# Prologue rework of the fused attention and MoE kernel: fourth weight-staging slot, extra PSUM banks for batch 0's QKV, per-part split semaphores, earlier late turns

A Trainium2 kernel in raw Bass, reviewed for correctness before it was run.

## The reference

~~~python
import numpy as np
import jax
import jax.numpy as jnp
def _softmax(x, axis=-1):
    return jax.nn.softmax(x, axis=axis)
def _gelu(x):
    return jax.nn.gelu(x, approximate=True)
def _silu(x):
    return jax.nn.silu(x)
def _sigmoid(x):
    return jax.nn.sigmoid(x)
def _layernorm(x, axis=-1, eps=1e-05):
    m = jnp.mean(x, axis=axis, keepdims=True)
    v = jnp.var(x, axis=axis, keepdims=True)
    return (x - m) / jnp.sqrt(v + eps)
def _scatter_add(tgt, idx, src, axis=0):
    return tgt.at[idx].add(src)
def _segment_sum(src, seg, n):
    return jax.ops.segment_sum(src, seg, n)
kernel_name = 'mk_seq_postln_d1_jaxref_r8_22b81a'
def setup_inputs(seed: int=0):
    np.random.seed(seed)
    _w = jnp.asarray
    def _L0_attn_setup():
        import jax, jax.numpy as jnp
        import numpy as np
        DIM = 512
        N_HEADS = 32
        N_KV_HEADS = 8
        HEAD_DIM = DIM // N_HEADS
        N_REP = N_HEADS // N_KV_HEADS
        ROPE_BASE = 500000.0
        B, S = (2, 256)
        def _rope_cos_sin(seq_len, head_dim):
            inv_freq = 1.0 / ROPE_BASE ** (jnp.arange(0, head_dim, 2, dtype=jnp.float32) / head_dim)
            t = jnp.arange(seq_len, dtype=jnp.float32)
            freqs = jnp.outer(t, inv_freq)
            return (jnp.cos(freqs), jnp.sin(freqs))
        def _apply_rope(x, cos, sin):
            half = x.shape[-1] // 2
            x1, x2 = (x[..., :half], x[..., half:])
            return jnp.concatenate([x1 * cos - x2 * sin, x2 * cos + x1 * sin], axis=-1)
        key = jax.random.key(seed)
        k1, k2, k3 = jax.random.split(key, 3)
        x = jax.random.normal(k1, (B, S, DIM), dtype=jnp.float32)
        qkv_out = (N_HEADS + 2 * N_KV_HEADS) * HEAD_DIM
        w_qkv = jax.random.normal(k2, (qkv_out, DIM), dtype=jnp.float32) * DIM ** (-0.5)
        w_o = jax.random.normal(k3, (DIM, DIM), dtype=jnp.float32) * DIM ** (-0.5)
        return {'x': x, 'w_qkv': w_qkv, 'w_o': w_o}
    _L0_attn_in = _L0_attn_setup()
    def _L0_ffn_setup():
        import jax, jax.numpy as jnp
        import numpy as np
        B, S, D, O, E, R = (4, 256, 512, 512, 8, 16)
        SCALING = 32.0 / 16.0
        MAX_THRESHOLD = 0.125
        key = jax.random.key(seed)
        ks = jax.random.split(key, 8)
        return {'x': jax.random.normal(ks[0], (B, S, D), jnp.float32), 'W_base': jax.random.normal(ks[1], (O, D), jnp.float32) * (1.0 / np.sqrt(D)), 'b_base': jax.random.normal(ks[2], (O,), jnp.float32) * 0.02, 'W_gate': jax.random.normal(ks[3], (E, D), jnp.float32) * (1.0 / np.sqrt(D)), 'W_thr': jax.random.normal(ks[4], (D,), jnp.float32) * (1.0 / np.sqrt(D)), 'b_thr': jax.random.normal(ks[5], (1,), jnp.float32) * 0.02, 'A_w': jax.random.normal(ks[6], (E, R, D), jnp.float32) * (1.0 / np.sqrt(D)), 'B_w': jax.random.normal(ks[7], (E, O, R), jnp.float32) * (1.0 / np.sqrt(R))}
    _L0_ffn_in = _L0_ffn_setup()
    _d = {'L0_attn_x': _L0_attn_in['x'], 'L0_attn_w_qkv': _L0_attn_in['w_qkv'], 'L0_attn_w_o': _L0_attn_in['w_o'], 'L0_ffn_W_base': _L0_ffn_in['W_base'], 'L0_ffn_b_base': _L0_ffn_in['b_base'], 'L0_ffn_W_gate': _L0_ffn_in['W_gate'], 'L0_ffn_W_thr': _L0_ffn_in['W_thr'], 'L0_ffn_b_thr': _L0_ffn_in['b_thr'], 'L0_ffn_A_w': _L0_ffn_in['A_w'], 'L0_ffn_B_w': _L0_ffn_in['B_w']}
    _x0 = _d['L0_attn_x']
    _d['L0_attn_x'] = jax.random.normal(jax.random.fold_in(jax.random.key(seed), 1), (4, 256, 512), dtype=_x0.dtype)
    del _x0
    return _d
def reference(L0_attn_x, L0_attn_w_qkv, L0_attn_w_o, L0_ffn_W_base, L0_ffn_b_base, L0_ffn_W_gate, L0_ffn_W_thr, L0_ffn_b_thr, L0_ffn_A_w, L0_ffn_B_w):
    def _L0_attn_ref(x, w_qkv, w_o):
        import jax, jax.numpy as jnp
        import numpy as np
        DIM = 512
        N_HEADS = 32
        N_KV_HEADS = 8
        HEAD_DIM = DIM // N_HEADS
        N_REP = N_HEADS // N_KV_HEADS
        ROPE_BASE = 500000.0
        B, S = (2, 256)
        def _rope_cos_sin(seq_len, head_dim):
            inv_freq = 1.0 / ROPE_BASE ** (jnp.arange(0, head_dim, 2, dtype=jnp.float32) / head_dim)
            t = jnp.arange(seq_len, dtype=jnp.float32)
            freqs = jnp.outer(t, inv_freq)
            return (jnp.cos(freqs), jnp.sin(freqs))
        def _apply_rope(x, cos, sin):
            half = x.shape[-1] // 2
            x1, x2 = (x[..., :half], x[..., half:])
            return jnp.concatenate([x1 * cos - x2 * sin, x2 * cos + x1 * sin], axis=-1)
        batch, seq_len, _ = x.shape
        qkv = jnp.einsum('bsd,od->bso', x, w_qkv)
        q_size = N_HEADS * HEAD_DIM
        kv_size = N_KV_HEADS * HEAD_DIM
        q = qkv[:, :, :q_size].reshape(batch, seq_len, N_HEADS, HEAD_DIM).transpose(0, 2, 1, 3)
        k = qkv[:, :, q_size:q_size + kv_size].reshape(batch, seq_len, N_KV_HEADS, HEAD_DIM).transpose(0, 2, 1, 3)
        v = qkv[:, :, q_size + kv_size:].reshape(batch, seq_len, N_KV_HEADS, HEAD_DIM).transpose(0, 2, 1, 3)
        cos, sin = _rope_cos_sin(seq_len, HEAD_DIM)
        cos = cos[None, None]
        sin = sin[None, None]
        q = _apply_rope(q, cos, sin)
        k = _apply_rope(k, cos, sin)
        k = jnp.repeat(k, N_REP, axis=1)
        v = jnp.repeat(v, N_REP, axis=1)
        scale = 1.0 / np.sqrt(HEAD_DIM).astype(np.float32)
        scores = jnp.einsum('bhqd,bhkd->bhqk', q, k) * scale
        causal = jnp.tril(jnp.ones((seq_len, seq_len), dtype=bool))
        scores = jnp.where(causal, scores, jnp.finfo(scores.dtype).min)
        attn = jax.nn.softmax(scores, axis=-1)
        out = jnp.einsum('bhqk,bhkd->bhqd', attn, v)
        out = out.transpose(0, 2, 1, 3).reshape(batch, seq_len, N_HEADS * HEAD_DIM)
        return jnp.einsum('bso,do->bsd', out, w_o)
    def _L0_ffn_ref(x, W_base, b_base, W_gate, W_thr, b_thr, A_w, B_w):
        import jax, jax.numpy as jnp
        import numpy as np
        B, S, D, O, E, R = (4, 256, 512, 512, 8, 16)
        SCALING = 32.0 / 16.0
        MAX_THRESHOLD = 0.125
        base = jnp.einsum('bsd,od->bso', x, W_base) + b_base
        xf = x.reshape(-1, D)
        gate = jax.nn.softmax(xf @ W_gate.T, axis=-1)
        thr = jax.nn.sigmoid(xf @ W_thr + b_thr[0]) * MAX_THRESHOLD
        adapted = gate - thr[:, None]
        selected = (adapted >= 0).astype(x.dtype)
        w = adapted * selected
        wsum = jnp.sum(w, axis=-1, keepdims=True)
        wsum = jnp.where(wsum == 0, jnp.ones_like(wsum), wsum)
        w = w / wsum
        h = jnp.einsum('nd,erd->ner', xf, A_w)
        moe = jnp.einsum('ner,ne,eor->no', h, w, B_w) * SCALING
        return base + moe.reshape(base.shape)
    x = L0_attn_x
    x = _layernorm(x + _L0_attn_ref(x, L0_attn_w_qkv, L0_attn_w_o), axis=-1)
    x = _layernorm(x + _L0_ffn_ref(x, L0_ffn_W_base, L0_ffn_b_base, L0_ffn_W_gate, L0_ffn_W_thr, L0_ffn_b_thr, L0_ffn_A_w, L0_ffn_B_w), axis=-1)
    return x
_drawn_inputs = setup_inputs
def setup_inputs(seed=0):
    import zlib
    import numpy as np
    out = dict(_drawn_inputs(seed))
    spreads = {}
    factors = {'L0_ffn_b_base': 5.53}
    for name, (base, spread) in spreads.items():
        noise = np.random.default_rng([zlib.crc32(name.encode()), seed]).standard_normal(out[name].shape)
        drawn = base * np.exp(spread * noise) if base else spread * noise
        out[name] = jnp.asarray(drawn.astype(out[name].dtype))
    for name, factor in factors.items():
        out[name] = (out[name] * factor).astype(out[name].dtype)
    return out
~~~

## The kernel before

This version passed the check below.

Parts that the change does not touch are left out, as marked.

~~~python
from contextlib import ExitStack
import math
import concourse.bass as bass
from concourse import mybir
F32 = mybir.dt.float32
F32R = mybir.dt.float32r
BF16 = mybir.dt.bfloat16
F16 = mybir.dt.float16
ALU = mybir.AluOpType
ACT = mybir.ActivationFunctionType
AX = mybir.AxisListType
P = 128
B, S, D = 4, 256, 512
NT = S // P
KC = D // P
G, R, DH = 8, 4, 16
H = G * R
QK = (R + 1) * P
QKV = QK + G * DH
E, LR = 8, 16
AG = E * LR + E + 2
EPS = 1e-5
SCALING = 2.0
MAX_THRESHOLD = 0.125
SCALE = 1.0 / math.sqrt(DH)
LIFT = math.log(1024.0) / SCALE
Q_PARTS = (0, 1, 0, 1, 2, 0)
K_PARTS = (0, 0, 1, 1, 0, 2)
ROWS = 16 * len(Q_PARTS)
VC = 3 * DH + 1
UNITS = B * G
PCOLS = R * S + R * P
MASKED = -1e37
WARM_UP = 80
V_RING = 3
LAG_ST, LAG_SPLIT, LAG_PV, LAG_GATHER = 6, 7, 8, 8
STEPS = UNITS + 2 * G + 2
def build(nc, xT, x, wqkv, wo, wb, ag, bw, bbase, bthr, tab, out):
    ctx = ExitStack()
    with ctx:
        def sb(name, shape, dt):
            return ctx.enter_context(nc.sbuf_tensor(name, shape, dt))
        def sem(name):
            return ctx.enter_context(nc.semaphore(name))
        raw = sb("raw", [P, 3, QKV], F32)
        wq_hi, wq_lo = (sb(n, [P, KC, QKV], F32R) for n in ("wq_hi", "wq_lo"))
        wo_hi, wo_lo = (sb(n, [P, KC, D], F32R) for n in ("wo_hi", "wo_lo"))
# ... lines 48 to 90 left out
        mask_b = sb("mask_b", [P, P], BF16)
        b_row = sb("b_row", [P, D], F32)
        b_thr = sb("b_thr", [P, 1], F32)
        tables = sb("tables", [P, 2, S], F32)
        half = sb("half", [P, NT], F32)
        score = [ctx.enter_context(nc.psum_tensor(f"score{i}", [P, 512], F32)) for i in range(2)]
        st_a = ctx.enter_context(nc.psum_tensor("st_a", [P, 1024], F32))
        st_b = ctx.enter_context(nc.psum_tensor("st_b", [P, 512], F32))
        o_ps = ctx.enter_context(nc.psum_tensor("o_ps", [P, 512], F32))
        acc = ctx.enter_context(nc.psum_tensor("acc", [P, 512], F32))
        turn_ps = ctx.enter_context(nc.psum_tensor("turn", [P, 512], F32))
        o_view = o_ps[:, 0:NT * R * VC].rearrange("p (n c) -> p n c", c=VC)
        raw_in = [sem(f"raw_in{i}") for i in range(3)]
        raw_hi = sem("raw_hi")
        raw_lo = sem("raw_lo")
        xT_in, x_in, small_in = sem("xT_in"), sem("x_in"), sem("small_in")
        xT_hi_done, xT_lo_done = sem("xT_hi_done"), sem("xT_lo_done")
        consts, ones = sem("consts"), sem("ones")
        acc_full, acc_free = sem("acc_full"), sem("acc_free")
        turn_full, turn_free = sem("turn_full"), sem("turn_free")
        swap_done, rope_done, rest_done = sem("swap_done"), sem("rope_done"), sem("rest_done")
        v_step = sem("v_step")
        part_done = sem("part_done")
        aug_in = [sem(f"aug_in{i}") for i in range(2)]
        max_in = [sem(f"max_in{i}") for i in range(2)]
        score_full, score_free = sem("score_full"), sem("score_free")
        st_full, exp_done, masked, p1_done = sem("st_full"), sem("exp_done"), sem("masked"), sem("p1_done")
        p2_dve, p2_pool = sem("p2_dve"), sem("p2_pool")
        pv_done, o_evac, o_scaled = sem("pv_done"), sem("o_evac"), sem("o_scaled")
        turn_hi = sem("turn_hi")
        stat_done, rstd_done, ln_done, yb_done = sem("stat_done"), sem("rstd_done"), sem("ln_done"), sem("yb_done")
        gate_act, gate_dve, hw_done = sem("gate_act"), sem("gate_dve"), sem("hw_done")
        dve_chain, pool_chain = sem("dve_chain"), sem("pool_chain")
        stored = [sem(f"stored{i}") for i in range(NT)]
        ACC, TURN = ("qkv", "wo", "adapt", "ffn"), ("max", "attnT", "yT", "hT")
        def qkv_steps(b):
            return {1: (-1, 1, 2), 2: (5, 7, 9), 3: (14, 15, 16)}[b]
        def tasks(j):
            todo = []
# ... lines 130 to 143 left out
            if j % 4 == 0 and 0 < j <= UNITS:
                todo.insert(0, ("max", (j - 1) // G, (j // 4 - 1) % 2))
            return todo
        def turns(j, late):
            now = [t for t in tasks(j) if t[0] in TURN]
            return [t for t in now if (t[0] + str(t[2]) in ("attnT0", "yT1", "hT1")) == late]
        def dense_of(j):
            return [t for t in tasks(j) if t[0] in ACC]
        prologue = [("qkv", 0, i) for i in range(3)]
        order = prologue + [t for j in range(-1, STEPS) for t in dense_of(j)]
        order += [t for j in range(STEPS) for late in (False, True) for t in turns(j, late)]
        def nth(task, kinds):
            return sum(t[0] in kinds for t in order[:order.index(task)])
        chunks = [(wqkv[:, k, :], QKV, wq_hi[:, k, :], wq_lo[:, k, :], 1.0) for k in range(KC)]
        chunks += [(wo[:, k, :], D, wo_hi[:, k, :], wo_lo[:, k, :], 1.0) for k in range(KC)]
        chunks += [(wb[:, k, :], D, wb_hi[:, k, :], wb_lo[:, k, :], 1.0) for k in range(KC)]
        chunks += [(ag, KC * AG, ag_hi[:, :, :].rearrange("p k n -> p (k n)"),
                    ag_lo[:, :, :].rearrange("p k n -> p (k n)"), 1.0)]
        chunks += [(bw, D, bw_hi[:, :], bw_lo[:, :], SCALING)]
        chunk_step = {n: 1 + (n - KC) for n in range(KC, len(chunks))}
        block = ctx.enter_context(nc.Block())
        @block.sync
        def _(sp):
            def load_chunk(n):
                if n >= 3:
                    sp.wait_ge(raw_lo, n - 2)
                sp.dma_start(raw[:, n % 3, 0:chunks[n][1]], chunks[n][0]).then_inc(raw_in[n % 3], 16)
            def load_xT(b):
                if b:
                    sp.wait_ge(xT_lo_done, b)
                sp.dma_start(xT_raw[:, :, :], xT[b]).then_inc(xT_in, 16)
            def fill_aug(b):
                i = b % 2
                if b >= 2:
                    sp.wait_ge(st_full, 2 * G * (b - 1))
                sp.wait_ge(part_done, 9 * (b + 1))
                for s in range(len(Q_PARTS)):
                    sp.dma_start(q_aug[i][16 * s:16 * s + 16, :, :],
                                 part[Q_PARTS[s]][:, 0:R, :]).then_inc(aug_in[i], 16)
                    sp.dma_start(k_aug[i][16 * s:16 * s + 16, :, :],
                                 part[K_PARTS[s]][:, R, :]).then_inc(aug_in[i], 16)
            def fill_max(b, half_):
                n = 2 * b + half_
                sp.wait_ge(turn_free, nth(("max", b, half_), TURN) + 1)
                for c in range(2):
                    for t in range(NT):
                        sp.dma_start(q_aug[b % 2][ROWS + c:ROWS + c + 1, 4 * R * half_:4 * R * (half_ + 1), t * P:(t + 1) * P],
                                     m_part[c][t * 4 * R:(t + 1) * 4 * R, :]).then_inc(max_in[n % 2], 16)
            load_xT(0)
            for n in range(3):
                load_chunk(n)
            sp.dma_start(tables[:, :, :], tab).then_inc(small_in, 16)
            sp.dma_start(b_row[:, :], bbase).then_inc(small_in, 16)
            sp.dma_start(b_thr[:, :], bthr).then_inc(small_in, 16)
            load_chunk(3)
            load_xT(1)
            fill_aug(0)
            for j in range(STEPS):
                for n in chunk_step:
                    if chunk_step[n] == j + 1:
                        load_chunk(n)
                for b in range(B):
                    if b > 1 and j == max(qkv_steps(b)[0] - 4, 0):
                        load_xT(b)
                    if j == G * b + 14:
                        if b:
                            sp.wait_ge(acc_free, nth(("wo", b - 1, 1), ACC) + 1)
                        sp.dma_start(x_tok[:, :, :], x[b]).then_inc(x_in, 16)
                for kind, b, t in tasks(j):
                    if kind == "max":
# ... lines 214 to 217 left out
                for kind, b, t in dense_of(j - 1):
                    if kind == "ffn":
                        sp.wait_ge(ln_done, 4 * b + 2 + t + 1)
                        sp.dma_start(out[b][:, t, :], s_buf[:, t, :]).then_inc(stored[t], 16)
            for t in range(NT):
                sp.wait_ge(stored[t], 16 * B)
        @block.tensor
        def _(pe):
            def take(task, kinds, full, free):
                n = nth(task, kinds)
                if n:
                    pe.wait_ge(free, n)
            def three(dst, a_hi, a_lo, b_hi, b_lo, first, last):
                pe.matmul(dst, a_hi, b_hi, start=first, stop=False)
                pe.matmul(dst, a_hi, b_lo, start=False, stop=False)
                return pe.matmul(dst, a_lo, b_hi, start=False, stop=last)
            def dense_quarter(task, q):
                kind, b, t = task
                if q == 0:
                    take(task, ACC, acc_full, acc_free)
                if kind == "qkv":
                    if q == 0 and t == 0:
                        pe.wait_ge(xT_hi_done, b + 1)
                        pe.wait_ge(xT_lo_done, b + 1)
                    if t < 2:
                        tile, ks, dst = 2 * t + q // 2, (2 * (q % 2), 2 * (q % 2) + 1), acc[:, (q // 2) * S:(q // 2 + 1) * S]
                    elif q < 2:
                        tile, ks, dst = R, (2 * q, 2 * q + 1), acc[:, 0:S]
                    if t < 2 or q < 2:
                        for k in ks:
                            if b == 0 and t == 0 and q < 2:
                                pe.wait_ge(raw_hi, k + 1)
                                pe.wait_ge(raw_lo, k + 1)
                            c = slice(tile * P, (tile + 1) * P)
                            last = three(dst, wq_hi[:, k, c], wq_lo[:, k, c], xT_hi[:, k, :], xT_lo[:, k, :],
                                         k == 0, k == KC - 1)
                    else:
                        for k in range(KC):
                            c = slice((q - 2) * P, (q - 1) * P)
                            last = three(acc[:, S + (q - 2) * P:S + (q - 1) * P], xT_hi[:, k, c], xT_lo[:, k, c],
                                         wq_hi[:, k, QK:QKV], wq_lo[:, k, QK:QKV], k == 0, k == KC - 1)
                elif kind == "adapt":
                    tt = q // 2
                    pe.wait_ge(turn_free, nth(("yT", b, tt), TURN) + 1)
                    for k in (2 * (q % 2), 2 * (q % 2) + 1):
                        if b == 0 and q == 0:
                            pe.wait_ge(raw_lo, 3 * KC + 1)
                        last = three(acc[:, tt * S:tt * S + AG], aT_hi[:, tt, k, :], aT_lo[:, tt, k, :],
                                     ag_hi[:, k, :], ag_lo[:, k, :], k == 0, k == KC - 1)
                else:
                    if q == 0:
                        pe.wait_ge(turn_free, nth(("attnT" if kind == "wo" else "yT", b, t), TURN) + 1)
                        if b == 0 and t == 0:
                            pe.wait_ge(raw_lo, 2 * KC if kind == "wo" else 3 * KC + 2)
                    hi, lo = (wo_hi, wo_lo) if kind == "wo" else (wb_hi, wb_lo)
                    last = three(acc[:, :], aT_hi[:, t, q, :], aT_lo[:, t, q, :], hi[:, q, :], lo[:, q, :],
                                 q == 0, q == KC - 1 and kind == "wo")
                    if kind == "ffn" and q == KC - 1:
                        pe.wait_ge(turn_free, nth(("hT", b, t), TURN) + 1)
                        last = three(acc[:, :], hT_hi[:, t, :], hT_lo[:, t, :], bw_hi[:, :], bw_lo[:, :], False, True)
                if q == 3:
                    last.then_inc(acc_full, 1)
            def scores(u, n):
                b, g = divmod(u, G)
                if g == 0 and n == 0:
                    pe.wait_ge(aug_in[b % 2], 16 * 12 * (b // 2 + 1))
                    if b == 0:
                        pe.wait_ge(consts, 3)
# ... lines 286 to 298 left out
            def scores_t(u, late):
# ... lines 300 to 305 left out
                if u:
                    pe.wait_ge(exp_done, 2 * u if late else 2 * u - 1)
                q, k = q_aug[b % 2], k_aug[b % 2]
                if late:
# ... lines 310 to 342 left out
            def turn_rows(task, src, ready, count):
# ... lines 344 to 347 left out
                last.then_inc(turn_full, 1)
            def turn(task):
                kind, b, t = task
                if kind == "max":
# ... lines 352 to 372 left out
            for j in range(STEPS):
# ... lines 374 to 381 left out
                if third:
                    values(j - LAG_PV)
                for task in turns(j, False):
                    turn(task)
                dense(j, 0)
                dense(j, 1)
                if first:
                    scores(j, 2)
                dense(j, 2)
                dense(j, 3)
                for task in turns(j, True):
                    turn(task)
        @block.scalar
        def _(act):
            def high(n):
                act.wait_ge(raw_in[n % 3], 16 * (n // 3 + 1))
                _, cols, hi, _, scale = chunks[n]
                act.activation(hi, raw[:, n % 3, 0:cols], ACT.Copy, scale=scale).then_inc(raw_hi, 1)
            def x_high(b):
                act.wait_ge(xT_in, 16 * (b + 1))
                if b:
                    act.wait_ge(acc_full, nth(("qkv", b - 1, 2), ACC) + 1)
                act.activation(xT_hi[:, :, :], xT_raw[:, :, :], ACT.Copy).then_inc(xT_hi_done, 1)
            def qkv(b, i):
                act.wait_ge(acc_full, nth(("qkv", b, i), ACC) + 1)
                n = 3 * b + i
                if n:
                    act.wait_ge(rope_done, n)
                w = 2 * S if i < 2 else S
                act.activation(swapped[0:64, 0:w], acc[64:128, 0:w], ACT.Copy).then_inc(swap_done, 1)
                act.activation(swapped[64:128, 0:w], acc[0:64, 0:w], ACT.Copy).then_inc(swap_done, 1)
                if i == 2:
                    if b >= V_RING:
                        act.wait_ge(pv_done, G * (b - V_RING + 1))
                    v = v_aug[:, b % V_RING, :, :, :]
                    src = acc[:, S:2 * S].rearrange("p (t g d) -> p t g d", t=NT, g=G)
                    act.activation(v[:, :, :, 0:DH], src, ACT.Copy).then_inc(v_step, 1)
            def v_second(b):
                act.wait_ge(acc_free, nth(("qkv", b, 2), ACC) + 1)
                act.activation(v_aug[:, b % V_RING, :, :, DH:2 * DH], v_rest[:, :, :, :], ACT.Copy).then_inc(v_step, 1)
            def exps(u, late):
                i = u % 2
                if not late:
# ... lines 425 to 427 left out
                    act.wait_ge(st_full, 2 * u + 1)
                    act.activation(prob[:, i, 0:R * S], st_a[:, :], ACT.Exp, scale=SCALE).then_inc(exp_done, 1)
                else:
                    act.wait_ge(st_full, 2 * u + 2)
                    act.activation(prob[:, i, R * S:PCOLS], st_b[:, :], ACT.Exp, scale=SCALE).then_inc(exp_done, 1)
            def first_part(u):
                i = u % 2
                act.wait_ge(masked, 2 * u + 2)
                if u >= 2:
                    act.wait_ge(pv_done, u - 1)
                act.activation(p1[:, i, :], prob[:, i, :], ACT.Copy).then_inc(p1_done, 1)
            def turned(task):
                kind, b, t = task
                act.wait_ge(turn_full, nth(task, TURN) + 1)
                if kind == "attnT" and b:
                    act.wait_ge(acc_full, nth(("ffn", b - 1, t), ACC) + 1)
                if kind == "yT":
                    act.wait_ge(acc_full, nth(("wo", b, t), ACC) + 1)
                act.activation(aT_hi[:, t, :, :].rearrange("p k q -> p (k q)"), turn_ps[:, :], ACT.Copy).then_inc(turn_hi, 1)
            def h_turned(task):
                kind, b, t = task
                act.wait_ge(turn_full, nth(task, TURN) + 1)
                if b:
                    act.wait_ge(acc_full, nth(("ffn", b - 1, t), ACC) + 1)
                act.activation(hT_hi[:, t, :], turn_ps[:, 0:P], ACT.Copy).then_inc(turn_hi, 1)
            def adapt(task):
                kind, b, t = task
                act.wait_ge(acc_full, nth(task, ACC) + 1)
                if b:
                    act.wait_ge(hw_done, b)
                act.activation(h_raw[:, :, :], acc[:, :].rearrange("p (t n) -> p t n", t=NT)[:, :, 0:AG],
                               ACT.Copy).then_inc(acc_free, 1)
            def normalize(n, src, dst, t):
                act.wait_ge(rstd_done, n + 1)
                act.activation(dst, src, ACT.Identity, bias=shift[:, t:t + 1],
                               scale=rstd[:, t:t + 1]).then_inc(ln_done, 1)
            def turn(task):
                if task[0] in ("attnT", "yT"):
                    turned(task)
                if task[0] == "hT":
                    h_turned(task)
            def gate(b):
                act.wait_ge(gate_dve, b + 1)
                if b == 0:
                    act.wait_ge(consts, 4)
                for t in range(NT):
                    act.activation(gate_e[:, t, :], h_raw[:, t, E * LR:E * LR + E], ACT.Exp, bias=neg_top[:, t:t + 1],
                                   accum_out=gate_c[:, 0, t:t + 1]).then_inc(gate_act, 1)
                act.activation(gate_c[:, 1, :], h_raw[:, :, AG - 2], ACT.Exp, scale=-1.0,
                               bias=b_thr[:, 0:1]).then_inc(gate_act, 1)
            def tiles_of(i):
                return slice(2 * i, min(2 * i + 2, R + 1))
            def split_first(b, i):
                act.wait_ge(rope_done, 3 * b + i + 1)
                if b:
                    act.wait_ge(aug_in[(b - 1) % 2], 16 * 12 * ((b - 1) // 2 + 1))
                act.activation(part[0][:, tiles_of(i), :], qk[:, tiles_of(i), :], ACT.Copy).then_inc(part_done, 1)
            def split_second(b, i):
                act.wait_ge(rest_done, 3 * b + i + 1)
                act.activation(part[1][:, tiles_of(i), :], qk[:, tiles_of(i), :], ACT.Copy).then_inc(part_done, 1)
            x_high(0)
            for n in range(KC):
                high(n)
            for i in range(3):
                qkv(0, i)
                split_first(0, i)
                split_second(0, i)
            v_second(0)
            x_high(1)
            for j in range(STEPS):
                before = dense_of(j - 1)
                if 0 <= j - LAG_SPLIT < UNITS:
                    first_part(j - LAG_SPLIT)
                for task in turns(j - 1, True):
                    turn(task)
                for kind, b, t in before:
                    if kind == "qkv":
                        qkv(b, t)
                    if kind == "adapt":
                        adapt((kind, b, t))
                if 0 <= j - LAG_ST < UNITS:
                    exps(j - LAG_ST, False)
                if 0 <= j - LAG_ST < UNITS:
                    exps(j - LAG_ST, True)
                for task in turns(j, False):
                    turn(task)
                for kind, b, t in dense_of(j - 2):
                    if kind == "qkv":
                        split_first(b, t)
                for kind, b, t in before:
                    if kind == "wo":
# ... lines 519 to 525 left out
                for kind, b, t in dense_of(j - 2):
                    if kind == "qkv":
                        split_second(b, t)
                for n in chunk_step:
                    if chunk_step[n] == j:
                        high(n)
                for b in range(2, B):
                    if j == qkv_steps(b)[0] - 1:
                        x_high(b)
        @block.vector
        def _(dve):
            links = [0]
            def link(ins):
                links[0] += 1
                ins.then_inc(dve_chain, 1)
                dve.wait_ge(dve_chain, links[0])
            def low(n):
                dve.wait_ge(raw_hi, n + 1)
                _, cols, hi, lo, scale = chunks[n]
                dve.scalar_tensor_tensor(lo, raw[:, n % 3, 0:cols], scale, hi.bitcast(F32), ALU.mult,
                                         ALU.subtract).then_inc(raw_lo, 1)
            def x_low(b):
                dve.wait_ge(xT_hi_done, b + 1)
                dve.tensor_tensor(xT_lo[:, :, :], xT_raw[:, :, :], xT_hi[:, :, :].bitcast(F32),
                                  ALU.subtract).then_inc(xT_lo_done, 1)
            def qkv(b, i):
                n = 3 * b + i
                dve.wait_ge(acc_full, nth(("qkv", b, i), ACC) + 1)
                if n == 0:
                    dve.wait_ge(small_in, 48)
                if n:
                    dve.wait_ge(rope_done, n)
                dve.wait_ge(swap_done, 2 * n + 2)
                if i == 2:
                    dve.wait_ge(v_step, 3 * b + 1)
                tiles = 2 if i < 2 else 1
                cos = tables[:, 0:1, :].broadcast_to([P, tiles, S])
                ins = dve.tensor_tensor(roped_cos[:, 0:tiles * S].rearrange("p (i t) -> p i t", i=tiles),
                                        acc[:, 0:tiles * S].rearrange("p (i t) -> p i t", i=tiles), cos, ALU.mult)
                if i == 2:
                    ins = dve.tensor_tensor(v_rest[:, :, :, :],
                                            acc[:, S:2 * S].rearrange("p (t g d) -> p t g d", t=NT, g=G),
                                            v_aug[:, b % V_RING, :, :, 0:DH], ALU.subtract)
                ins.then_inc(acc_free, 1)
            def maximum(u, i):
                b, g = divmod(u, G)
                n = u // 4
                if u % 4 == 0 and i == 0 and n >= 2:
                    dve.wait_ge(turn_full, nth(("max", (n - 2) // 2, n % 2), TURN) + 1)
                t, first, heads = ((0, 0, 4), (1, 0, 2), (1, 2, 2))[i]
                use = 3 * u + i
                dve.wait_ge(score_full, use + 1)
                at = R * (g % 4) + first
                dve.tensor_reduce(neg_max[:, n % 2, t, at:at + heads],
                                  score[use % 2][:, :].rearrange("p (h k) -> p h k", h=heads), AX.X, ALU.max,
                                  negate=True).then_inc(score_free, 1)
            def max_parts(b, half_):
                n = 2 * b + half_
                dve.wait_ge(turn_full, nth(("max", b, half_), TURN) + 1)
                if n:
                    dve.wait_ge(max_in[(n - 1) % 2], 64 * ((n - 1) // 2 + 1))
                src = turn_ps[0:NT * 4 * R, 0:P]
                link(dve.tensor_scalar(m_part[0][:, :], src, LIFT, None, ALU.add))
                dve.scalar_tensor_tensor(m_part[1][:, :], src, LIFT, m_part[0][:, :], ALU.add,
                                         ALU.subtract).then_inc(turn_free, 1)
            def second_part(u):
                i = u % 2
                dve.wait_ge(p1_done, u + 1)
                c = slice(0, R * S)
                dve.tensor_tensor(p2[:, i, c], prob[:, i, c], p1[:, i, c], ALU.subtract).then_inc(p2_dve, 1)
            def gather(u):
                i = u % 2
# ... lines 598 to 603 left out
            def turned(task):
                kind, b, t = task
                dve.wait_ge(turn_hi, nth(task, ("attnT", "yT", "hT")) + 1)
                if kind == "hT":
                    hi, lo, src = hT_hi[:, t, :], hT_lo[:, t, :], turn_ps[:, 0:P]
                else:
                    hi, lo = (x_[:, t, :, :].rearrange("p k q -> p (k q)") for x_ in (aT_hi, aT_lo))
                    src = turn_ps[:, :]
                dve.tensor_tensor(lo, src, hi.bitcast(F32), ALU.subtract).then_inc(turn_free, 1)
            def statistics(task):
                kind, b, t = task
                dve.wait_ge(acc_full, nth(task, ACC) + 1)
                if kind == "wo":
                    dve.wait_ge(x_in, 16 * (b + 1))
# ... lines 618 to 620 left out
                else:
                    dve.wait_ge(yb_done, NT * b + t + 1)
                    res, dst = s_buf[:, t, :], y_buf[:, t, :]
                dve.tensor_tensor(dst, acc[:, :], res, ALU.add).then_inc(acc_free, 1)
                dve.wait_ge(acc_free, nth(task, ACC) + 1)
                link(dve.bn_stats(stats[:, t, :], dst))
                dve.bn_aggr(mean_var[:, t, :], stats[:, t, :]).then_inc(stat_done, 1)
# ... lines 628 to 633 left out
            def gate_top(b):
                dve.wait_ge(acc_free, nth(("adapt", b, 0), ACC) + 1)
                dve.tensor_reduce(neg_top[:, :], h_raw[:, :, E * LR:E * LR + E], AX.X, ALU.max,
                                  negate=True).then_inc(gate_dve, 1)
            def gate_one(b):
                dve.wait_ge(gate_act, 3 * (b + 1))
# ... lines 640 to 655 left out
            def gate_weights(b):
# ... lines 657 to 660 left out
                if b:
                    dve.wait_ge(turn_full, nth(("hT", b - 1, NT - 1), TURN) + 1)
                for t in range(NT):
                    ins = dve.tensor_tensor(h_w[:, t, :].rearrange("p (e r) -> p e r", e=E),
                                            h_raw[:, t, 0:E * LR].rearrange("p (e r) -> p e r", e=E),
                                            gate_w[:, t, :].unsqueeze(2).broadcast_to([P, E, LR]), ALU.mult)
                ins.then_inc(hw_done, 1)
            def turn(task):
                if task[0] == "max":
                    max_parts(task[1], task[2])
                else:
                    turned(task)
            def rotate(i):
                tiles = 2 if i < 2 else 1
                sin = tables[:, 1:2, :].broadcast_to([P, tiles, S])
                swap = swapped[:, 0:tiles * S].rearrange("p (i t) -> p i t", i=tiles)
                link(dve.tensor_tensor(swap, swap, sin, ALU.mult))
                dve.tensor_tensor(qk[:, 2 * i:2 * i + tiles, :].rearrange("p i t -> p (i t)"), roped_cos[:, 0:tiles * S],
                                  swapped[:, 0:tiles * S], ALU.add).then_inc(rope_done, 1)
            def split(i):
                c = slice(2 * i, min(2 * i + 2, R + 1))
                dve.wait_ge(part_done, 3 * i + 1)
                dve.tensor_tensor(qk[:, c, :], qk[:, c, :], part[0][:, c, :], ALU.subtract).then_inc(rest_done, 1)
                dve.wait_ge(part_done, 3 * i + 2)
                dve.wait_ge(rest_done, i + 1)
                dve.tensor_tensor(part[2][:, c, :], qk[:, c, :], part[1][:, c, :], ALU.subtract).then_inc(part_done, 1)
            for i in range(2):
                dve.memset(k_aug[i][ROWS:ROWS + 2, :, :], 1.0).then_inc(ones, 1)
            dve.memset(v_aug[:, :, :, :, 3 * DH:VC], 1.0).then_inc(ones, 1)
            x_low(0)
            for n in range(KC):
                low(n)
            for i in range(3):
                qkv(0, i)
                rotate(i)
                split(i)
            x_low(1)
            for j in range(STEPS):
                first = j < UNITS
                gates = [b for kind, b, t in dense_of(j - 1) if kind == "adapt"]
                for task in dense_of(j - 1):
                    if task[0] in ("wo", "ffn"):
                        statistics(task)
                if first:
                    maximum(j, 0)
                for task in turns(j - 1, True):
                    turn(task)
                for kind, b, t in dense_of(j - 1):
                    if kind == "qkv":
                        qkv(b, t)
                for b in gates:
                    gate_top(b)
                if 0 <= j - LAG_SPLIT < UNITS:
                    second_part(j - LAG_SPLIT)
                if first:
                    maximum(j, 1)
                for task in turns(j, False):
                    turn(task)
                for b in gates:
                    gate_one(b)
# ... lines 721 to 738 left out
        def _(pool):
# ... lines 740 to 752 left out
            pool.memset(half[:, :], -0.5)
            pool.wait_ge(small_in, 48)
            pool.tensor_scalar(b_thr[:, :], b_thr[:, :], -1.0, 0.0, ALU.mult, ALU.add).then_inc(consts, 1)
            def qkv(b, i):
                n = 3 * b + i
                tiles = 2 if i < 2 else 1
                w = tiles * S
                pool.wait_ge(swap_done, 2 * n + 2)
                sin = tables[:, 1:2, :].broadcast_to([P, tiles, S])
                swap = swapped[:, 0:w].rearrange("p (i t) -> p i t", i=tiles)
                link(pool.tensor_tensor(swap, swap, sin, ALU.mult))
                pool.wait_ge(acc_free, nth(("qkv", b, i), ACC) + 1)
                if b and i == 0:
                    pool.wait_ge(part_done, 3 * b)
                pool.tensor_tensor(qk[:, 2 * i:2 * i + tiles, :].rearrange("p i t -> p (i t)"), roped_cos[:, 0:w],
                                   swapped[:, 0:w], ALU.add).then_inc(rope_done, 1)
            def v_third(b):
                pool.wait_ge(v_step, 3 * b + 2)
                pool.tensor_tensor(v_aug[:, b % V_RING, :, :, 2 * DH:3 * DH], v_rest[:, :, :, :],
                                   v_aug[:, b % V_RING, :, :, DH:2 * DH], ALU.subtract).then_inc(v_step, 1)
            def split_first(b, i):
                c = slice(2 * i, min(2 * i + 2, R + 1))
                pool.wait_ge(part_done, 9 * b + 3 * i + 1)
                pool.tensor_tensor(qk[:, c, :], qk[:, c, :], part[0][:, c, :], ALU.subtract).then_inc(rest_done, 1)
            def split_second(b, i):
                c = slice(2 * i, min(2 * i + 2, R + 1))
                pool.wait_ge(part_done, 9 * b + 3 * i + 2)
                pool.wait_ge(rest_done, 3 * b + i + 1)
                pool.tensor_tensor(part[2][:, c, :], qk[:, c, :], part[1][:, c, :], ALU.subtract).then_inc(part_done, 1)
            def mask(u):
                i = u % 2
                for c, width in ((0, S), (R * S, P)):
                    pool.wait_ge(exp_done, 2 * u + (2 if c else 1))
                    v = prob[:, i, c:c + R * width].rearrange("p (r q) -> p r q", r=R)[:, :, 0:P]
                    pool.affine_select(out=v, in_=v, compare_op=ALU.is_ge, fill=0.0, base=0,
                                       pattern=[[0, R], [1, P]], channel_multiplier=-1).then_inc(masked, 1)
            def second_part(u):
                i = u % 2
                c = slice(R * S, PCOLS)
                pool.wait_ge(p1_done, u + 1)
                pool.tensor_tensor(p2[:, i, c], prob[:, i, c], p1[:, i, c], ALU.subtract).then_inc(p2_pool, 1)
            def scale(u):
                b, g = divmod(u, G)
                i = u % 2
                pool.wait_ge(o_evac, 2 * u + 2)
                if b and g == 0:
                    pool.wait_ge(turn_full, nth(("attnT", b - 1, NT - 1), TURN) + 1)
                dst = attn[:, :, g * R * DH:(g + 1) * R * DH].rearrange("p t (r d) -> p t r d", r=R)
                src = o_sum[:, i, :, :].rearrange("p (t r) d -> p t r d", t=NT)
                inv = o_inv[:, i, :].rearrange("p (t r) -> p t r", t=NT).unsqueeze(3).broadcast_to([P, NT, R, DH])
                pool.tensor_tensor(dst, src, inv, ALU.mult).then_inc(o_scaled, 1)
            def inverse_deviation(n, t):
                pool.wait_ge(stat_done, n + 1)
                link(pool.tensor_scalar(var_eps[:, t:t + 1], mean_var[:, t, 1:2], EPS, 0.0, ALU.add, ALU.add))
                link(pool.tensor_tensor(rstd[:, t:t + 1], var_eps[:, t:t + 1], half[:, t:t + 1], ALU.pow))
                pool.tensor_scalar(shift[:, t:t + 1], mean_var[:, t, 0:1], rstd[:, t:t + 1], -1.0, ALU.mult,
                                   ALU.mult).then_inc(rstd_done, 1)
            v_third(0)
            for j in range(STEPS):
# ... lines 812 to 835 left out
def kernel(L0_attn_x, L0_attn_w_qkv, L0_attn_w_o, L0_ffn_W_base, L0_ffn_b_base, L0_ffn_W_gate, L0_ffn_W_thr,
# ... lines 837 to 870 left out
    aps = {n: nc.dram_tensor(f"in_{n}", a.shape, mybir.dt.from_np(a.dtype), kind="ExternalInput").ap()
           for n, a in arrays.items()}
    out = nc.dram_tensor("out", (B, S, D), F32, kind="ExternalOutput").ap()
# ... lines 874 to 879 left out
~~~

## The change

The change shortens the start of the kernel. Chunk 3 of the QKV weight is staged in the still idle `x_tok`, so all four chunks load at once, and batch 0's three QKV tasks get a bank each (`acc`, `st_b`, `o_ps`), so the tensor engine need not wait for evacuation between them. `part_done` becomes one semaphore per split part, so `fill_aug` can start copying a part as soon as that part is complete. Inside the main loop the late turns go ahead of `first_part` and `maximum(j, 0)`, and the warm-up is shortened to match.

~~~diff
--- before.py
+++ after.py
@@ -30,9 +30,9 @@
 VC = 3 * DH + 1
 UNITS = B * G
 PCOLS = R * S + R * P
 MASKED = -1e37
-WARM_UP = 80
+WARM_UP = 56
 V_RING = 3
 LAG_ST, LAG_SPLIT, LAG_PV, LAG_GATHER = 6, 7, 8, 8
 STEPS = UNITS + 2 * G + 2
 def build(nc, xT, x, wqkv, wo, wb, ag, bw, bbase, bthr, tab, out):
@@ -99,9 +99,9 @@
         o_ps = ctx.enter_context(nc.psum_tensor("o_ps", [P, 512], F32))
         acc = ctx.enter_context(nc.psum_tensor("acc", [P, 512], F32))
         turn_ps = ctx.enter_context(nc.psum_tensor("turn", [P, 512], F32))
         o_view = o_ps[:, 0:NT * R * VC].rearrange("p (n c) -> p n c", c=VC)
-        raw_in = [sem(f"raw_in{i}") for i in range(3)]
+        raw_in = [sem(f"raw_in{i}") for i in range(4)]
         raw_hi = sem("raw_hi")
         raw_lo = sem("raw_lo")
         xT_in, x_in, small_in = sem("xT_in"), sem("x_in"), sem("small_in")
         xT_hi_done, xT_lo_done = sem("xT_hi_done"), sem("xT_lo_done")
@@ -109,9 +109,9 @@
         acc_full, acc_free = sem("acc_full"), sem("acc_free")
         turn_full, turn_free = sem("turn_full"), sem("turn_free")
         swap_done, rope_done, rest_done = sem("swap_done"), sem("rope_done"), sem("rest_done")
         v_step = sem("v_step")
-        part_done = sem("part_done")
+        part_done = [sem(f"part_done{i}") for i in range(3)]
         aug_in = [sem(f"aug_in{i}") for i in range(2)]
         max_in = [sem(f"max_in{i}") for i in range(2)]
         score_full, score_free = sem("score_full"), sem("score_free")
         st_full, exp_done, masked, p1_done = sem("st_full"), sem("exp_done"), sem("masked"), sem("p1_done")
@@ -159,44 +159,53 @@
         chunks += [(wb[:, k, :], D, wb_hi[:, k, :], wb_lo[:, k, :], 1.0) for k in range(KC)]
         chunks += [(ag, KC * AG, ag_hi[:, :, :].rearrange("p k n -> p (k n)"),
                     ag_lo[:, :, :].rearrange("p k n -> p (k n)"), 1.0)]
         chunks += [(bw, D, bw_hi[:, :], bw_lo[:, :], SCALING)]
+        raw_slot = [raw[:, i, :] for i in range(3)] + [x_tok[:, :, :].rearrange("p t d -> p (t d)")]
+        def slot(n):
+            return n if n < 4 else (n - 4) % 3
+        def arrived(n):
+            return 16 * (1 if n < 4 else (n - 4) // 3 + 2)
         chunk_step = {n: 1 + (n - KC) for n in range(KC, len(chunks))}
+        def bank(task):
+            return {("qkv", 0, 1): st_b, ("qkv", 0, 2): o_ps}.get(task, acc)
         block = ctx.enter_context(nc.Block())
         @block.sync
         def _(sp):
             def load_chunk(n):
-                if n >= 3:
-                    sp.wait_ge(raw_lo, n - 2)
-                sp.dma_start(raw[:, n % 3, 0:chunks[n][1]], chunks[n][0]).then_inc(raw_in[n % 3], 16)
+                if n >= 4:
+                    sp.wait_ge(raw_lo, n - 3 if n < 7 else n - 2)
+                sp.dma_start(raw_slot[slot(n)][:, 0:chunks[n][1]], chunks[n][0]).then_inc(raw_in[slot(n)], 16)
             def load_xT(b):
                 if b:
                     sp.wait_ge(xT_lo_done, b)
                 sp.dma_start(xT_raw[:, :, :], xT[b]).then_inc(xT_in, 16)
             def fill_aug(b):
                 i = b % 2
                 if b >= 2:
                     sp.wait_ge(st_full, 2 * G * (b - 1))
-                sp.wait_ge(part_done, 9 * (b + 1))
-                for s in range(len(Q_PARTS)):
-                    sp.dma_start(q_aug[i][16 * s:16 * s + 16, :, :],
-                                 part[Q_PARTS[s]][:, 0:R, :]).then_inc(aug_in[i], 16)
-                    sp.dma_start(k_aug[i][16 * s:16 * s + 16, :, :],
-                                 part[K_PARTS[s]][:, R, :]).then_inc(aug_in[i], 16)
+                for n in range(3):
+                    sp.wait_ge(part_done[n], 3 * (b + 1))
+                    for s in range(len(Q_PARTS)):
+                        if Q_PARTS[s] == n:
+                            sp.dma_start(q_aug[i][16 * s:16 * s + 16, :, :],
+                                         part[n][:, 0:R, :]).then_inc(aug_in[i], 16)
+                        if K_PARTS[s] == n:
+                            sp.dma_start(k_aug[i][16 * s:16 * s + 16, :, :],
+                                         part[n][:, R, :]).then_inc(aug_in[i], 16)
             def fill_max(b, half_):
                 n = 2 * b + half_
                 sp.wait_ge(turn_free, nth(("max", b, half_), TURN) + 1)
                 for c in range(2):
                     for t in range(NT):
                         sp.dma_start(q_aug[b % 2][ROWS + c:ROWS + c + 1, 4 * R * half_:4 * R * (half_ + 1), t * P:(t + 1) * P],
                                      m_part[c][t * 4 * R:(t + 1) * 4 * R, :]).then_inc(max_in[n % 2], 16)
             load_xT(0)
-            for n in range(3):
+            for n in range(4):
                 load_chunk(n)
             sp.dma_start(tables[:, :, :], tab).then_inc(small_in, 16)
             sp.dma_start(b_row[:, :], bbase).then_inc(small_in, 16)
             sp.dma_start(b_thr[:, :], bthr).then_inc(small_in, 16)
-            load_chunk(3)
             load_xT(1)
             fill_aug(0)
             for j in range(STEPS):
                 for n in chunk_step:
@@ -232,10 +241,14 @@
                 pe.matmul(dst, a_hi, b_lo, start=False, stop=False)
                 return pe.matmul(dst, a_lo, b_hi, start=False, stop=last)
             def dense_quarter(task, q):
                 kind, b, t = task
+                acc = bank(task)
                 if q == 0:
-                    take(task, ACC, acc_full, acc_free)
+                    if task == ("qkv", 1, 0):
+                        pe.wait_ge(acc_free, 1)
+                    elif (kind, b) != ("qkv", 0):
+                        pe.wait_ge(acc_free, nth(task, ACC))
                 if kind == "qkv":
                     if q == 0 and t == 0:
                         pe.wait_ge(xT_hi_done, b + 1)
                         pe.wait_ge(xT_lo_done, b + 1)
@@ -393,17 +406,18 @@
                     turn(task)
         @block.scalar
         def _(act):
             def high(n):
-                act.wait_ge(raw_in[n % 3], 16 * (n // 3 + 1))
+                act.wait_ge(raw_in[slot(n)], arrived(n))
                 _, cols, hi, _, scale = chunks[n]
-                act.activation(hi, raw[:, n % 3, 0:cols], ACT.Copy, scale=scale).then_inc(raw_hi, 1)
+                act.activation(hi, raw_slot[slot(n)][:, 0:cols], ACT.Copy, scale=scale).then_inc(raw_hi, 1)
             def x_high(b):
                 act.wait_ge(xT_in, 16 * (b + 1))
                 if b:
                     act.wait_ge(acc_full, nth(("qkv", b - 1, 2), ACC) + 1)
                 act.activation(xT_hi[:, :, :], xT_raw[:, :, :], ACT.Copy).then_inc(xT_hi_done, 1)
             def qkv(b, i):
+                acc = bank(("qkv", b, i))
                 act.wait_ge(acc_full, nth(("qkv", b, i), ACC) + 1)
                 n = 3 * b + i
                 if n:
                     act.wait_ge(rope_done, n)
@@ -480,12 +494,12 @@
             def split_first(b, i):
                 act.wait_ge(rope_done, 3 * b + i + 1)
                 if b:
                     act.wait_ge(aug_in[(b - 1) % 2], 16 * 12 * ((b - 1) // 2 + 1))
-                act.activation(part[0][:, tiles_of(i), :], qk[:, tiles_of(i), :], ACT.Copy).then_inc(part_done, 1)
+                act.activation(part[0][:, tiles_of(i), :], qk[:, tiles_of(i), :], ACT.Copy).then_inc(part_done[0], 1)
             def split_second(b, i):
                 act.wait_ge(rest_done, 3 * b + i + 1)
-                act.activation(part[1][:, tiles_of(i), :], qk[:, tiles_of(i), :], ACT.Copy).then_inc(part_done, 1)
+                act.activation(part[1][:, tiles_of(i), :], qk[:, tiles_of(i), :], ACT.Copy).then_inc(part_done[1], 1)
             x_high(0)
             for n in range(KC):
                 high(n)
             for i in range(3):
@@ -495,12 +509,12 @@
             v_second(0)
             x_high(1)
             for j in range(STEPS):
                 before = dense_of(j - 1)
+                for task in turns(j - 1, True):
+                    turn(task)
                 if 0 <= j - LAG_SPLIT < UNITS:
                     first_part(j - LAG_SPLIT)
-                for task in turns(j - 1, True):
-                    turn(task)
                 for kind, b, t in before:
                     if kind == "qkv":
                         qkv(b, t)
                     if kind == "adapt":
@@ -541,16 +555,17 @@
                 dve.wait_ge(dve_chain, links[0])
             def low(n):
                 dve.wait_ge(raw_hi, n + 1)
                 _, cols, hi, lo, scale = chunks[n]
-                dve.scalar_tensor_tensor(lo, raw[:, n % 3, 0:cols], scale, hi.bitcast(F32), ALU.mult,
+                dve.scalar_tensor_tensor(lo, raw_slot[slot(n)][:, 0:cols], scale, hi.bitcast(F32), ALU.mult,
                                          ALU.subtract).then_inc(raw_lo, 1)
             def x_low(b):
                 dve.wait_ge(xT_hi_done, b + 1)
                 dve.tensor_tensor(xT_lo[:, :, :], xT_raw[:, :, :], xT_hi[:, :, :].bitcast(F32),
                                   ALU.subtract).then_inc(xT_lo_done, 1)
             def qkv(b, i):
                 n = 3 * b + i
+                acc = bank(("qkv", b, i))
                 dve.wait_ge(acc_full, nth(("qkv", b, i), ACC) + 1)
                 if n == 0:
                     dve.wait_ge(small_in, 48)
                 if n:
@@ -676,15 +691,17 @@
                 swap = swapped[:, 0:tiles * S].rearrange("p (i t) -> p i t", i=tiles)
                 link(dve.tensor_tensor(swap, swap, sin, ALU.mult))
                 dve.tensor_tensor(qk[:, 2 * i:2 * i + tiles, :].rearrange("p i t -> p (i t)"), roped_cos[:, 0:tiles * S],
                                   swapped[:, 0:tiles * S], ALU.add).then_inc(rope_done, 1)
-            def split(i):
+            def split_first(i):
                 c = slice(2 * i, min(2 * i + 2, R + 1))
-                dve.wait_ge(part_done, 3 * i + 1)
+                dve.wait_ge(part_done[0], i + 1)
                 dve.tensor_tensor(qk[:, c, :], qk[:, c, :], part[0][:, c, :], ALU.subtract).then_inc(rest_done, 1)
-                dve.wait_ge(part_done, 3 * i + 2)
+            def split_second(i):
+                c = slice(2 * i, min(2 * i + 2, R + 1))
+                dve.wait_ge(part_done[1], i + 1)
                 dve.wait_ge(rest_done, i + 1)
-                dve.tensor_tensor(part[2][:, c, :], qk[:, c, :], part[1][:, c, :], ALU.subtract).then_inc(part_done, 1)
+                dve.tensor_tensor(part[2][:, c, :], qk[:, c, :], part[1][:, c, :], ALU.subtract).then_inc(part_done[2], 1)
             for i in range(2):
                 dve.memset(k_aug[i][ROWS:ROWS + 2, :, :], 1.0).then_inc(ones, 1)
             dve.memset(v_aug[:, :, :, :, 3 * DH:VC], 1.0).then_inc(ones, 1)
             x_low(0)
@@ -692,20 +709,21 @@
                 low(n)
             for i in range(3):
                 qkv(0, i)
                 rotate(i)
-                split(i)
+                split_first(i)
+                split_second(i)
             x_low(1)
             for j in range(STEPS):
                 first = j < UNITS
                 gates = [b for kind, b, t in dense_of(j - 1) if kind == "adapt"]
                 for task in dense_of(j - 1):
                     if task[0] in ("wo", "ffn"):
                         statistics(task)
+                for task in turns(j - 1, True):
+                    turn(task)
                 if first:
                     maximum(j, 0)
-                for task in turns(j - 1, True):
-                    turn(task)
                 for kind, b, t in dense_of(j - 1):
                     if kind == "qkv":
                         qkv(b, t)
                 for b in gates:
@@ -761,25 +779,25 @@
                 sin = tables[:, 1:2, :].broadcast_to([P, tiles, S])
                 swap = swapped[:, 0:w].rearrange("p (i t) -> p i t", i=tiles)
                 link(pool.tensor_tensor(swap, swap, sin, ALU.mult))
                 pool.wait_ge(acc_free, nth(("qkv", b, i), ACC) + 1)
-                if b and i == 0:
-                    pool.wait_ge(part_done, 3 * b)
+                if i == 0:
+                    pool.wait_ge(part_done[2], 3 * b)
                 pool.tensor_tensor(qk[:, 2 * i:2 * i + tiles, :].rearrange("p i t -> p (i t)"), roped_cos[:, 0:w],
                                    swapped[:, 0:w], ALU.add).then_inc(rope_done, 1)
             def v_third(b):
                 pool.wait_ge(v_step, 3 * b + 2)
                 pool.tensor_tensor(v_aug[:, b % V_RING, :, :, 2 * DH:3 * DH], v_rest[:, :, :, :],
                                    v_aug[:, b % V_RING, :, :, DH:2 * DH], ALU.subtract).then_inc(v_step, 1)
             def split_first(b, i):
                 c = slice(2 * i, min(2 * i + 2, R + 1))
-                pool.wait_ge(part_done, 9 * b + 3 * i + 1)
+                pool.wait_ge(part_done[0], 3 * b + i + 1)
                 pool.tensor_tensor(qk[:, c, :], qk[:, c, :], part[0][:, c, :], ALU.subtract).then_inc(rest_done, 1)
             def split_second(b, i):
                 c = slice(2 * i, min(2 * i + 2, R + 1))
-                pool.wait_ge(part_done, 9 * b + 3 * i + 2)
+                pool.wait_ge(part_done[1], 3 * b + i + 1)
                 pool.wait_ge(rest_done, 3 * b + i + 1)
-                pool.tensor_tensor(part[2][:, c, :], qk[:, c, :], part[1][:, c, :], ALU.subtract).then_inc(part_done, 1)
+                pool.tensor_tensor(part[2][:, c, :], qk[:, c, :], part[1][:, c, :], ALU.subtract).then_inc(part_done[2], 1)
             def mask(u):
                 i = u % 2
                 for c, width in ((0, S), (R * S, P)):
                     pool.wait_ge(exp_done, 2 * u + (2 if c else 1))
~~~

## The check

The check is the build for the chip, then a run in the instruction-level simulator with its race detector on. The run must end, and the outputs must be finite and agree with the reference within bounds. The ways it can end:

A. it passes
B. a data race: two accesses to the same memory (SBUF, PSUM or DRAM) that nothing orders, a PSUM bank conflict among them
C. a semaphore race: a wait that different increments can meet, or an increment or clear that is not ordered with a wait and can change what the wait sees
D. deadlock or hang: instructions wait on each other for ever, whether the build finds the cycle, the simulator stops, or the run times out
E. NaN or inf turns up in an output or on the way
F. wrong values: finite, but they differ from the reference by more than the check allows
G. a read of memory that was never written or still holds another tile's data, or an access out of bounds
H. the build refuses the kernel: no space, an operand or instruction that the hardware rules do not allow, or a check of the builder such as low-precision accumulation
I. the chip stops the program with an error

## The review, before the run

**Staging slots.** `slot` maps chunks 0 to 3 to slots 0 to 3, then 4, 7, 10, 13 to slot 0, 5, 8, 11 to slot 1, and 6, 9, 12 to slot 2.
- `arrived` gives 16 for the first four chunks, then 32, 48, 64 and 80 on slot 0, which matches the loads.
- Reuse waits: chunks 4, 5, 6 wait for `raw_lo` 1, 2, 3 (chunks 0, 1, 2 consumed). Chunk 7 waits for 5 (chunk 4 consumed), and `n - 2` holds from there on.
- `low(n)` waits for `raw_hi`, so `raw_lo` also covers the scalar engine's read.

**`x_tok` as slot 3.** Chunk 3 needs 768 columns. `x_tok` holds one [256, 512] batch as two tiles of 512, which flattens to 1024.
- The load of `x[0]` at `j == 14` has no wait of its own.
- By then SP has passed `load_chunk(7)` with `raw_lo >= 5`. That covers `low(3)`, and through `raw_hi` and `raw_in[3]` also `high(3)` and the DMA. Ordered.

**PSUM banks in the prologue.** `st_b` and `o_ps` are [P, 512] F32, one bank each.
- Each accumulation group finishes before the next starts in its bank.
- PE, ACT and DVE all take the tensor from `bank(...)`. Functions that do not rebind `acc` still see the outer one.
- `("qkv", 1, 0)` reuses `acc` after `acc_free >= 1`. The first increment is DVE's evacuation of `qkv(0, 0)`, which itself waited for `swap_done >= 2`, so ACT's reads are covered.
- `("qkv", 1, 1)` at step 1 waits for `acc_free >= 4`. DVE has then evacuated `st_b` and `o_ps`, and it had waited for `swap_done` and `v_step`.
- The first transposed scores (lag 6) and values (lag 8) come later, so a missing `exp_done` wait at u = 0 does no harm.
- `x_high(1)` still waits for `acc_full >= 3`, so PE running ahead cannot lose `xT_hi`. `x_low(1)` follows it.

**`part_done`.** Parts 0 and 1 are incremented only by ACT, three per batch. Part 2 is incremented by DVE for batch 0 and by Pool afterwards.
- Pool's first increment follows its own wait `part_done[2] >= 3`, so the two sources are ordered.
- Waits of `3*b + i + 1` match the counts. From batch 2 on, `3*b` at `i == 0` is met by earlier Pool work: batch 1's last QKV is at step 2, batch 2's first at step 5.
- `fill_aug` still issues 12 copies: six for part 0, four for part 1, two for part 2. The `16 * 12` waits hold.
- Every part is overwritten only after all 12 copies of the previous batch. ACT waits for `aug_in`, and Pool inherits that through `part_done[1]`.

**Reordered turns.** This is where a cycle could arise.
- On DVE, `maximum(j, 0)` now sits behind the late turn of step j-1, which needs ACT's `turn_hi`, which needs PE's turn at the end of step j-1.
- PE's step j-1 needs at most work of DVE's step j-1. `scores(j, 2)` needs `maximum(j, 0)`, but it comes after that turn on PE.
- ACT's extra `acc_full` wait for `attnT` names `ffn(b-1, 0)`. A cycle needs that task to be the dense task of the step after the late turn. Eight dense tasks per eight-step batch, with `wo` directly behind `attnT0`, make that very unlikely.
- A Pool cycle would need `scale` to sit behind the next step's `second_part`. With `LAG_GATHER` equal to `LAG_PV` it most likely runs in the same step as the gather.
- Turn order on PE, ACT and DVE still agrees with `order`.

**Warm-up.** Only its length changes. Its destination bank is not shown. PE order protects the banks if it runs before batch 0's QKV; if it ran afterwards into `st_b` or `o_ps`, it would race the evacuation.

**Numerics.** Operands, rounding splits and layouts are unchanged. Three more semaphores fit easily.

Least trust: the reordered late turns, because the task schedule and the Pool loop are only partly visible, and then the unseen warm-up bank.

A 82%, B 5%, C 3%, D 6%, E 0.5%, F 1%, G 1%, H 1%, I 0.5%.

Forecast: A

## The result

The version passed the check.

## Which parts matter

Each of these was run through the same check:

- the change without its part at lines 198 to 399 (from `load_chunk(3)`) of the kernel before: failed with a data race ("RaceCondition: Single-core race (core 0) / WRITE(x_tok) without proper synchronization with prior op WRITE(x_tok) that updates raw_in3 to 16, but this WRITE only waited on raw_in3 >= 0. Both are SDMA packets (numbered per (queue, engine) ring, over the whole run, in the order their producers registered them): prior is packets on HWDGE queue of SP (qSPDynamicHW) engines 0,1,2,3,4,5,6,7,8,9,10,11,12,13,14,15 (#4 on engine 0); current is packets on HWDGE queue of SP (qSPDynamicHW) engines 0,1,2,3,4,5,6,7,8,9,10,11,12,13,14,15 (#8 on engine 0): same ring (en")

## Why

The run shows that this version ends, that the race detector reports nothing, and that the outputs agree with the reference within the bounds. The one run with a part left out bears on the fourth staging slot. The rest below is read from the code.

**One write of chunk 3 into `x_tok`.** `for n in range(4)` now loads chunk 3, and the later `load_chunk(3)` is gone.
- The left-out part covers that deletion, the bank and wait changes in `dense_quarter`, and the change in `high`. Without it chunk 3 is loaded twice, and `if n >= 4` gives neither load a wait.
- The tool names both writes. SP issues `xT[0]` (#0), chunks 0 to 3 (#1 to #4), three small loads (#5 to #7), then `load_chunk(3)` again (#8). The message reports #4 against #8, with `raw_in3 >= 0`.
- Being on the same ring did not satisfy the detector. The Trainium skill's "DMA: Bandwidth & Descriptors" says likewise that a shared queue does not order two writes; the completion semaphore does.

**`x[0]` into `x_tok`.** `if j == G * b + 14` issues this load at j = 14, and for b = 0 it has no wait of its own.
- Chunk 7 is loaded at j = 3 after `raw_lo` reaches 5, and chunk 13 at j = 9 after it reaches 11.
- `low(3)` is the fourth increment, all of them come from the vector engine, and `low` waits for `raw_hi`. Both reads of chunk 3 are therefore over. Chunk 3 needs 768 columns and the flattened `x_tok` has 1024.

**Reuse of the three `raw` slots.** Chunks 4 to 6 wait for `raw_lo` 1 to 3, and from chunk 7 on `n - 2` waits for the chunk three earlier.
- Keeping `n - 3` at chunk 7 would wait for 4 while chunk 4, the fifth, could still be in use: a race (not run).
- `arrived` gives 32, 48, 64 and 80 on slot 0. Giving 16 for chunk 4 would let chunk 0's arrival satisfy it (not run).

**Batch 0's banks.** The tensor, scalar and vector engines all take the bank from `bank(...)`.
- `("qkv", 1, 0)` returns to `acc` after `acc_free` reaches 1. That increment is the vector engine's evacuation of task (0, 0), which waited for `swap_done` 2, so the scalar engine's reads are done too.
- `("qkv", 1, 1)`, at step 1, waits for 4. `st_b` and `o_ps` are then evacuated well before lags 6 and 8 use them.
- Rebinding `acc` on one engine only would make another read a different bank from the one written (not run on its own).

**`part_done`.** Each part gets three increments per batch, and `fill_aug` still issues 6 + 4 + 2 = 12 copies, as `16 * 12` demands.
- For part 2 the vector engine adds the first three. Pool waits for `part_done[2]` at 3 before batch 1's `qk` write, so the two sources are ordered.

**Late turns.** Putting them before `first_part` and `maximum(j, 0)` made no cycle in the run. On the vector engine a late turn needs the tensor engine's previous step, which comes before `scores(j, 2)`.

The evidence does not isolate the banks, the split semaphores, the moved turns or the shorter warm-up. The left-out run also reverted the bank code of `dense_quarter`, but it stopped at the `x_tok` race. The warm-up's destination bank and the Pool loop lie in lines left out.

## On a chip

The pass does not show that 56 warm-up iterations still bring the tensor engine to full clock before the real work. The Trainium skill's "TensorE: Matmul & The Clock Gate" says the clock depends on about 3.4 µs of activity in a free-running window, so the effect can vary from run to run. Nothing shown is a run on a chip.

## The review in hindsight

The forecast was right. The deciding step was tracing `x_tok` as slot 3: "By then SP has passed `load_chunk(7)` with `raw_lo >= 5`." That turns a load with no wait of its own into an ordered one, with real numbers. Counting `acc_free` at 1 and 4 closed the bank reuse in the same way.

Two gaps are real. The review checked chunk 3 against the later `x[0]` load but never noted that the old `load_chunk(3)` had to go once `range(4)` loads it. The left-out run shows that deletion to be needed, and the diff shows both lines.

The reordered turns were closed with "very unlikely" and "most likely" rather than by a line. The review said so and named them as least trusted, and the lines that would settle them are partly left out.

## What to carry to other kernels

When a preload loop grows to take in an item that was loaded separately, check that the old load is removed: sharing a queue does not order two DMAs into the same bytes, so look for a wait, direct or through a consumer, that puts the first's completion and its readers before the second is issued. When an idle buffer is borrowed for staging, find the wait that covers its first ordinary write; it may stand several steps earlier in the issuing engine's program. When a ring gains a one-time slot, recompute the arrival value and the reuse wait for the first trips separately from the steady state.
